# A change to a kernel

A Trainium2 kernel in Tile for eight cores. Each change is traced through the code before it is run; then its result is given, and at the end why.

## The inputs

From the reference program:

~~~python
kernel_name = 'mk_seq_preln_d1_jaxref_r4_848234'
_drawn_inputs = setup_float32
def setup_float32(seed: int=0):
    np.random.seed(seed)
    _w = jnp.asarray
    def _L0_attn_setup():
        import jax, jax.numpy as jnp
        import numpy as np
        N_EMBD = 256
        N_HEAD = 16
        HEAD_DIM = N_EMBD // N_HEAD
        LATENT_DIM = N_EMBD // 2
        B, T = (4, 512)
        key = jax.random.key(0)
        ks = jax.random.split(key, 5)
        def init(k, fan_in, fan_out):
            bound = 1.0 / np.sqrt(fan_in)
            return jax.random.uniform(k, (fan_in, fan_out), jnp.float32, -bound, bound)
        return {'x': jax.random.normal(ks[0], (B, T, N_EMBD), jnp.float32), 'Wc_down': init(ks[1], N_EMBD, LATENT_DIM), 'Wq_up': init(ks[2], LATENT_DIM, N_EMBD), 'Wkv_up': init(ks[3], LATENT_DIM, 2 * HEAD_DIM), 'Wc_proj': init(ks[4], N_EMBD, N_EMBD)}
    _L0_attn_in = _L0_attn_setup()
    def _L0_ffn_setup():
        import jax, jax.numpy as jnp
        import numpy as np
        B, S, N_EMBD = (4, 1024, 256)
        HIDDEN = 4 * N_EMBD
        M_BITS_FC = 3
        M_BITS_PROJ = 3
        BLOCK_K = 32
        def block_quant(v, m_bits, bk):
            *lead, K = v.shape
            vb = v.reshape(*lead, K // bk, bk)
            amax = jnp.max(jnp.abs(vb), axis=-1, keepdims=True)
            tiny = jnp.asarray(2.0 ** (-126), v.dtype)
            e = jnp.floor(jnp.log2(jnp.maximum(amax, tiny)))
            scale = jnp.exp2(e - m_bits)
            q = jnp.round(vb / scale) * scale
            q = vb + jax.lax.stop_gradient(q - vb)
            return q.reshape(v.shape)
        def lowprec_linear(x, w, b, m_bits, bk):
            xq = block_quant(x, m_bits, bk)
            wq = block_quant(w, m_bits, bk)
            return jnp.einsum('bsk,nk->bsn', xq, wq) + b
        key = jax.random.key(0)
        k0, k1, k2 = jax.random.split(key, 3)
        x = jax.random.normal(k0, (B, S, N_EMBD), jnp.float32)
        w_fc = jax.random.normal(k1, (HIDDEN, N_EMBD), jnp.float32) * (1.0 / np.sqrt(N_EMBD))
        b_fc = jnp.zeros((HIDDEN,), jnp.float32)
        w_proj = jax.random.normal(k2, (N_EMBD, HIDDEN), jnp.float32) * (1.0 / np.sqrt(HIDDEN))
        b_proj = jnp.zeros((N_EMBD,), jnp.float32)
        return {'x': x, 'w_fc': w_fc, 'b_fc': b_fc, 'w_proj': w_proj, 'b_proj': b_proj}
    _L0_ffn_in = _L0_ffn_setup()
    _d = {'L0_attn_x': _L0_attn_in['x'], 'L0_attn_Wc_down': _L0_attn_in['Wc_down'], 'L0_attn_Wq_up': _L0_attn_in['Wq_up'], 'L0_attn_Wkv_up': _L0_attn_in['Wkv_up'], 'L0_attn_Wc_proj': _L0_attn_in['Wc_proj'], 'L0_ffn_w_fc': _L0_ffn_in['w_fc'], 'L0_ffn_b_fc': _L0_ffn_in['b_fc'], 'L0_ffn_w_proj': _L0_ffn_in['w_proj'], 'L0_ffn_b_proj': _L0_ffn_in['b_proj']}
    _x0 = _d['L0_attn_x']
    _d['L0_attn_x'] = jax.random.normal(jax.random.fold_in(jax.random.key(0), 1), (8, 1024, 256), dtype=_x0.dtype)
    del _x0
    return _d
def setup_float32(seed=0):
    import zlib
    import numpy as np
    out = dict(_drawn_inputs(seed))
    spreads = {'L0_ffn_b_fc': (0.0, 0.1), 'L0_ffn_b_proj': (0.0, 0.1)}
    factors = {}
    for name, (base, spread) in spreads.items():
        noise = np.random.default_rng([zlib.crc32(name.encode()), seed]).standard_normal(out[name].shape)
        drawn = base * np.exp(spread * noise) if base else spread * noise
        out[name] = jnp.asarray(drawn.astype(out[name].dtype))
    for name, factor in factors.items():
        out[name] = (out[name] * factor).astype(out[name].dtype)
    return out
def setup_inputs():
    return {k: jnp.asarray(v).astype(jnp.bfloat16) for k, v in setup_float32(0).items()}
~~~

## The kernel

This version passes the check below.

~~~python
from concourse import mybir
from concourse.masks import make_identity
F32 = mybir.dt.float32
BF = mybir.dt.bfloat16
I32 = mybir.dt.int32
ACT = mybir.ActivationFunctionType
ALU = mybir.AluOpType
AX = mybir.AxisListType
T = 1024
C = 256
NT = 8
H = 16
HID = 1024
def input_shard_spec():
    return {"L0_attn_x": (("core_a", "core_b", "hbm"), None, None)}
def kernel(tc, ins, outs):
    nc = tc.nc
    V, S, G, PE = nc.vector, nc.scalar, nc.gpsimd, nc.tensor
    x = ins["L0_attn_x"][0]
    wc, wq, wkv, wp = (ins["L0_attn_" + n] for n in ("Wc_down", "Wq_up", "Wkv_up", "Wc_proj"))
    wfc, bfc, wpr, bpr = (ins["L0_ffn_" + n] for n in ("w_fc", "b_fc", "w_proj", "b_proj"))
    out = outs[0]
    with (
        tc.sbuf_pool(name="const", bufs=1) as cst,
        tc.sbuf_pool(name="work", bufs=2) as wk,
        tc.sbuf_pool(name="prob", bufs=6) as pp,
        tc.psum_pool(name="big", bufs=2) as psb,
        tc.psum_pool(name="avp", bufs=1) as psa,
        tc.psum_pool(name="misc", bufs=3) as psm,
    ):
        x_sb = cst.tile([128, NT, C], BF, name="x_sb")
        xr = x.rearrange("(i p) c -> p i c", p=128)
        nc.sync.dma_start(out=x_sb[:, 0:1], in_=xr[:, 0:1])
        wc_sb = cst.tile([128, 2, 128], BF, name="wc_sb")
        nc.scalar.dma_start(out=wc_sb[:], in_=wc[:, :].rearrange("(k p) l -> p k l", p=128))
        wq_sb = cst.tile([128, 256], BF, name="wq_sb")
        nc.scalar.dma_start(out=wq_sb[:], in_=wq[:, :])
        wkv_sb = cst.tile([128, 32], BF, name="wkv_sb")
        nc.sync.dma_start(out=wkv_sb[:], in_=wkv[:, :])
        nc.sync.dma_start(out=x_sb[:, 1:4], in_=xr[:, 1:4])
        nc.sync.dma_start(out=x_sb[:, 4:8], in_=xr[:, 4:8])
        wp_sb = cst.tile([128, 2, 256], BF, name="wp_sb")
        nc.scalar.dma_start(out=wp_sb[:], in_=wp[:, :].rearrange("(k p) c -> p k c", p=128))
        wfc_sb = cst.tile([128, 8, 256], BF, name="wfc_sb")
        nc.sync.dma_start(out=wfc_sb[:], in_=wfc[:, :].rearrange("(n p) k -> p n k", p=128))
        wpr_sb = cst.tile([128, 2, 1024], BF, name="wpr_sb")
        nc.sync.dma_start(out=wpr_sb[:], in_=wpr[:, :].rearrange("(n p) k -> p n k", p=128))
        bfc_sb = cst.tile([1, HID], BF, name="bfc_sb")
        nc.scalar.dma_start(out=bfc_sb[:], in_=bfc[:].unsqueeze(0))
        bpr_sb = cst.tile([128, C], BF, name="bpr_sb")
        nc.scalar.dma_start(out=bpr_sb[:], in_=bpr[:].unsqueeze(0).to_broadcast([128, C]))
        idn = cst.tile([128, 128], BF, name="idn")
        make_identity(nc, idn[:])
        nidn = cst.tile([128, 128], BF, name="nidn")
        V.tensor_scalar(nidn[:], idn[:], -1.0, None, op0=ALU.mult)
        ones = cst.tile([1, 128], BF, name="ones")
        V.memset(ones[:], 1.0)
        sel = cst.tile([1, 4, 32], BF, name="sel")
        V.memset(sel[:], 0.0)
        V.memset(sel[:, :, 16:17], 1.0)
        wq_pad = cst.tile([128, 16, 32], BF, name="wq_pad")
        V.memset(wq_pad[:], 0.0)
        V.tensor_copy(wq_pad[:, :, 0:16], wq_sb[:].rearrange("p (h d) -> p h d", d=16))
        wk_pad = cst.tile([128, 4, 32], BF, name="wk_pad")
        V.memset(wk_pad[:], 0.0)
        V.tensor_copy(wk_pad[:, :, 0:16], wkv_sb[:, 0:16].unsqueeze(1).to_broadcast([128, 4, 16]))
        qT = cst.tile([128, NT, 4, 128], BF, name="qT")
        kT = cst.tile([128, NT, 128], BF, name="kT")
        v_ext = cst.tile([128, NT, 17], BF, name="v_ext")
        V.memset(v_ext[:, :, 16:17], 1.0)
        latT = cst.tile([128, NT, 128], BF, name="latT")
        obuf = cst.tile([128, NT, C], BF, name="obuf")
        every = cst.tile([128, 8, NT, C], BF, name="every")
        def rstd_of(mv, n, tag):
            v = wk.tile([128, n], F32, name=f"v{tag}")
            V.tensor_scalar(v[:], mv[:, :, 1], 1e-5, None, op0=ALU.add)
            sh = wk.tile([128, n], I32, name=f"sh{tag}")
            V.tensor_scalar(sh[:], v[:].bitcast(I32), 1, None, op0=ALU.logical_shift_right)
            y0 = wk.tile([128, n], I32, name=f"y0{tag}")
            V.tensor_scalar(y0[:], sh[:], -1.0, float(0x5F3759DF), op0=ALU.mult, op1=ALU.add)
            w = y0[:].bitcast(F32)
            for it, c in enumerate((3.0, 12.0, 768.0)):
                t = wk.tile([128, n], F32, name=f"t{it}{tag}")
                V.tensor_tensor(out=t[:], in0=w, in1=w, op=ALU.mult)
                V.tensor_tensor(out=t[:], in0=t[:], in1=v[:], op=ALU.mult)
                w2 = wk.tile([128, n], F32, name=f"w{it}{tag}")
                V.scalar_tensor_tensor(out=w2[:], in0=t[:], scalar=c, in1=w, op0=ALU.subtract, op1=ALU.mult)
                w = w2[:]
            r = wk.tile([128, n], F32, name=f"r{tag}")
            V.tensor_scalar(r[:], w, -1.0 / 8192.0, None, op0=ALU.mult)
            return r
        def magic(am, n, tag):
            e = wk.tile([128, n], I32, name=f"e{tag}")
            V.tensor_scalar(e[:], am.bitcast(I32), 0x7F800000, None, op0=ALU.bitwise_and)
            cm = wk.tile([128, n], BF, name=f"cm{tag}")
            V.tensor_scalar(cm[:], e[:].bitcast(F32), 2.0 ** -126, 24.0, op0=ALU.max, op1=ALU.mult)
            return cm
        def quantT(ps, z, cm, b0, nb):
            for b in range(nb):
                o = ps[:, b * 128:(b + 1) * 128]
                PE.matmul(o, lhsT=z[:, (b0 + b) * 128:(b0 + b + 1) * 128], rhs=idn[:], start=True, stop=False, skip_group_check=True)
                for q in range(4):
                    PE.matmul(o[32 * q:32 * q + 32, :], lhsT=cm[:, 4 * (b0 + b) + q:4 * (b0 + b) + q + 1].to_broadcast([128, 32]),
                              rhs=nidn[:], start=False, stop=True, skip_group_check=True, tile_position=(0, 32 * q))
        def qkv(i):
            st = wk.tile([128, 6], F32, name="st1")
            V.bn_stats(out=st[:], in_=x_sb[:, i])
            mv = wk.tile([128, 1, 2], F32, name="mv1")
            V.bn_aggr(out=mv[:, 0], in_=st[:])
            r = rstd_of(mv, 1, "l1")
            xn = wk.tile([128, C], BF, name="xn")
            V.tensor_scalar(xn[:], x_sb[:, i], mv[:, 0, 0:1], r[:], op0=ALU.subtract, op1=ALU.mult)
            tp = psm.tile([128, 2, 128], BF, name="tp", tag="m")
            for k in range(2):
                PE.transpose(tp[:, k], xn[:, k * 128:(k + 1) * 128], idn[:])
            xnT = wk.tile([128, 2, 128], BF, name="xnT")
            V.tensor_copy(xnT[:], tp[:])
            lp = psm.tile([128, 128], F32, name="lp", tag="m")
            for k in range(2):
                PE.matmul(lp[:], lhsT=wc_sb[:, k], rhs=xnT[:, k], start=(k == 0), stop=(k == 1))
            V.tensor_copy(latT[:, i], lp[:])
            kp = psm.tile([128, 256], F32, name="kp", tag="m")
            PE.matmul(kp[:, 0:128], lhsT=wk_pad[:].rearrange("p g d -> p (g d)"), rhs=latT[:, i], start=True, stop=False)
            PE.matmul(kp[:, 0:128], lhsT=sel[:].rearrange("p g d -> p (g d)"), rhs=ones[:], start=False, stop=True)
            V.tensor_copy(kT[:, i], kp[:, 0:128])
            vp = psm.tile([128, 16], F32, name="vp", tag="m")
            PE.matmul(vp[:], lhsT=latT[:, i], rhs=wkv_sb[:, 16:32], start=True, stop=True)
            V.tensor_copy(v_ext[:, i, 0:16], vp[:])
            qp = psm.tile([128, 4, 128], F32, name="qp", tag="m")
            for a in range(4):
                PE.matmul(qp[:, a], lhsT=wq_pad[:, 4 * a:4 * a + 4].rearrange("p g d -> p (g d)"), rhs=latT[:, i], start=True, stop=True)
            V.tensor_copy(qT[:, i], qp[:])
        w1T = cst.tile([128, 2, HID], BF, name="w1T")
        w2T = cst.tile([128, 8, C], BF, name="w2T")
        def quant_weights():
            for (w, nr, nk, dst) in ((wfc_sb, 8, 256, w1T), (wpr_sb, 2, 1024, w2T)):
                nb = nk // 32
                for r in range(nr):
                    am = wk.tile([128, nb], F32, name=f"wam{nk}")
                    V.tensor_reduce(am[:], w[:, r].rearrange("p (b k) -> p b k", k=32), axis=AX.X, op=ALU.max, apply_absolute_value=True)
                    cm = magic(am[:], nb, f"w{nk}")
                    z = wk.tile([128, nk], BF, name=f"wz{nk}")
                    G.tensor_tensor(out=z[:].rearrange("p (b k) -> p b k", k=32), in0=w[:, r].rearrange("p (b k) -> p b k", k=32),
                                    in1=cm[:].unsqueeze(2).to_broadcast([128, nb, 32]), op=ALU.add)
                    for b0 in range(0, nk // 128, 4):
                        nbk = min(4, nk // 128)
                        ps = psm.tile([128, nbk * 128], F32, name="wps", tag="m")
                        quantT(ps[:], z[:], cm, b0, nbk)
                        V.tensor_copy(dst[:, b0:b0 + nbk, r * 128:(r + 1) * 128], ps[:].rearrange("p (b n) -> p b n", n=128))
        def attn(i):
            av = psa.tile([128, H, 17], F32, name="av")
            first = True
            js = [i] + list(range(i))
            for j in js:
                for half in range(2):
                    sp = psb.tile([128, 2, 512], F32, name="sp", tag="b")
                    for gb in range(2):
                        g = 2 * half + gb
                        PE.matmul(sp[:, gb], lhsT=kT[32 * g:32 * g + 17, j], rhs=qT[32 * g:32 * g + 17, i], start=True, stop=True,
                                  tile_position=(32 * g, 0))
                    p = pp.tile([128, 2, 4, 128], BF, name="p")
                    S.activation(p[:].rearrange("p g a t -> p (g a t)"), sp[:].rearrange("p g n -> p (g n)"), ACT.Exp, scale=0.25)
                    if j == i:
                        pf = p[:].rearrange("p g a t -> p (g a) t")
                        G.affine_select(out=pf, in_=pf, pattern=[[0, 8], [1, 128]], compare_op=ALU.is_ge, fill=0.0, base=0, channel_multiplier=-1)
                    for gb in range(2):
                        for a in range(4):
                            h = 4 * a + 2 * half + gb
                            PE.matmul(av[:, h], lhsT=p[:, gb, a], rhs=v_ext[:, j], start=first, stop=(j == js[-1]), skip_group_check=True)
                            first = False
            return av
        def mid(i, av):
            rc = wk.tile([128, H], F32, name="rc")
            V.reciprocal(rc[:], av[:, :, 16])
            y = wk.tile([128, H, 16], BF, name="y")
            V.tensor_tensor(out=y[:], in0=av[:, :, 0:16], in1=rc[:].unsqueeze(2).to_broadcast([128, H, 16]), op=ALU.mult)
            yf = y[:].rearrange("p h d -> p (h d)")
            tp = psm.tile([128, 2, 128], BF, name="tpy", tag="m")
            for k in range(2):
                PE.transpose(tp[:, k], yf[:, k * 128:(k + 1) * 128], idn[:])
            yT = wk.tile([128, 2, 128], BF, name="yT")
            V.tensor_copy(yT[:], tp[:])
            op = psm.tile([128, C], F32, name="op", tag="m")
            for k in range(2):
                PE.matmul(op[:], lhsT=yT[:, k], rhs=wp_sb[:, k], start=(k == 0), stop=(k == 1))
            x1 = wk.tile([128, C], F32, name="x1", bufs=8)
            V.tensor_tensor(out=x1[:], in0=op[:], in1=x_sb[:, i], op=ALU.add)
            st = wk.tile([128, 6], F32, name="st2")
            V.bn_stats(out=st[:], in_=x1[:])
            mv = wk.tile([128, 1, 2], F32, name="mv2")
            V.bn_aggr(out=mv[:, 0], in_=st[:])
            r = rstd_of(mv, 1, "l2")
            xc = wk.tile([128, C], F32, name="xc")
            V.tensor_scalar(xc[:], x1[:], mv[:, 0, 0:1], r[:], op0=ALU.subtract, op1=ALU.mult)
            am = wk.tile([128, 8], F32, name="am1")
            V.tensor_reduce(am[:], xc[:].rearrange("p (b k) -> p b k", k=32), axis=AX.X, op=ALU.max, apply_absolute_value=True)
            cm = magic(am[:], 8, "x")
            z = wk.tile([128, C], BF, name="zx")
            G.tensor_tensor(out=z[:].rearrange("p (b k) -> p b k", k=32), in0=xc[:].rearrange("p (b k) -> p b k", k=32),
                            in1=cm[:].unsqueeze(2).to_broadcast([128, 8, 32]), op=ALU.add)
            ps = psm.tile([128, 256], F32, name="xqp", tag="m")
            quantT(ps[:], z[:], cm, 0, 2)
            xqT = wk.tile([128, 2, 128], BF, name="xqT", bufs=8)
            V.tensor_copy(xqT[:], ps[:].rearrange("p (k t) -> p k t", k=2))
            x1b = wk.tile([128, C], F32, name="x1b", bufs=8)
            G.tensor_tensor(out=x1b[:], in0=x1[:], in1=bpr_sb[:], op=ALU.add)
            return x1b, xqT
        def ffn(i, x1b, xqT):
            hp = psb.tile([128, 2, 512], F32, name="hp", tag="b")
            for nh in range(2):
                PE.matmul(hp[:, nh], lhsT=ones[:], rhs=bfc_sb[:, nh * 512:(nh + 1) * 512], start=True, stop=False)
                for k in range(2):
                    PE.matmul(hp[:, nh], lhsT=xqT[:, k], rhs=w1T[:, k, nh * 512:(nh + 1) * 512], start=False, stop=(k == 1))
            hs = wk.tile([128, HID], F32, name="hs", bufs=3)
            S.activation(hs[:], hp[:].rearrange("p a n -> p (a n)"), ACT.Gelu)
            am = wk.tile([128, 32], F32, name="am2")
            hb = hs[:].rearrange("p (b k) -> p b k", k=32)
            V.tensor_reduce(am[:], hb, axis=AX.X, op=ALU.max, apply_absolute_value=True)
            cm = magic(am[:], 32, "h")
            z = wk.tile([128, HID], BF, name="zh")
            G.tensor_tensor(out=z[:].rearrange("p (b k) -> p b k", k=32), in0=hb, in1=cm[:].unsqueeze(2).to_broadcast([128, 32, 32]), op=ALU.add)
            hqT = wk.tile([128, 8, 128], BF, name="hqT")
            for b0 in (0, 4):
                ps = psm.tile([128, 512], F32, name="hqp", tag="m")
                quantT(ps[:], z[:], cm, b0, 4)
                V.tensor_copy(hqT[:, b0:b0 + 4], ps[:].rearrange("p (k t) -> p k t", k=4))
            fp = psm.tile([128, C], F32, name="fp", tag="m")
            for n in range(8):
                PE.matmul(fp[:], lhsT=hqT[:, n], rhs=w2T[:, n], start=(n == 0), stop=(n == 7))
            V.tensor_tensor(out=obuf[:, i], in0=fp[:], in1=x1b[:], op=ALU.add)
        qkv(0)
        avs = {}
        pend = []
        for i in range(NT):
            av = attn(i)
            if i + 1 < NT:
                qkv(i + 1)
            if i == 0:
                quant_weights()
            pend.append((i, *mid(i, av)))
            if i in (3, 6, 7):
                for args in pend:
                    ffn(*args)
                pend = []
        with tc.collective(replica_groups=[list(range(8))], shared_outs=[every[:]], sems=1) as cc:
            (recv,) = cc.sems
            cc.remote_dma_broadcast_einops(every[:].rearrange("p r i c -> p r (i c)"), obuf[:].rearrange("p i c -> p (i c)"), remote_sem=recv, repeat="R p f -> S p R f")
            cc.wait_inc(recv, 16, acquire=[every[:]])
        nc.sync.dma_start(out=out[:, :, :].rearrange("r (i p) c -> p r i c", p=128), in_=every[:])
~~~

## The check

Each version is built for the chip and then run in the instruction-level simulator with its race detector on. The run must end, and the outputs must be finite and agree with the reference within bounds. A version can fail by a data race, a semaphore race, a deadlock, NaN or inf, wrong values, a read of memory that it has not written, or a refusal by the build. The simulator fills memory that was never written with NaN and refuses most reads of bytes that still belong to an earlier tile. Tile gives a tile its slot at its first write; tiles of one tag take their slots in the order in which the code first writes them, while other ready work may be reordered; a deadlock over slots is found when the kernel is built.

## Change 1, to the kernel above

~~~diff
--- before.py
+++ after.py
@@ -51,8 +51,8 @@
         nc.scalar.dma_start(out=bpr_sb[:], in_=bpr[:].unsqueeze(0).to_broadcast([128, C]))
         idn = cst.tile([128, 128], BF, name="idn")
         make_identity(nc, idn[:])
-        nidn = cst.tile([128, 128], BF, name="nidn")
-        V.tensor_scalar(nidn[:], idn[:], -1.0, None, op0=ALU.mult)
+        prm = cst.tile([128, 32, 4], BF, name="prm")
+        V.tensor_copy(prm[:], idn[:].rearrange("p (b k) -> p k b", b=4))
         ones = cst.tile([1, 128], BF, name="ones")
         V.memset(ones[:], 1.0)
         sel = cst.tile([1, 4, 32], BF, name="sel")
@@ -95,96 +95,111 @@
             cm = wk.tile([128, n], BF, name=f"cm{tag}")
             V.tensor_scalar(cm[:], e[:].bitcast(F32), 2.0 ** -126, 24.0, op0=ALU.max, op1=ALU.mult)
             return cm
-        def quantT(ps, z, cm, b0, nb):
-            for b in range(nb):
-                o = ps[:, b * 128:(b + 1) * 128]
-                PE.matmul(o, lhsT=z[:, (b0 + b) * 128:(b0 + b + 1) * 128], rhs=idn[:], start=True, stop=False, skip_group_check=True)
-                for q in range(4):
-                    PE.matmul(o[32 * q:32 * q + 32, :], lhsT=cm[:, 4 * (b0 + b) + q:4 * (b0 + b) + q + 1].to_broadcast([128, 32]),
-                              rhs=nidn[:], start=False, stop=True, skip_group_check=True, tile_position=(0, 32 * q))
-        def qkv(i):
+        def q_z(eng, z, v, cm, nh):
+            eng.tensor_tensor(out=z.rearrange("p (h k b) -> p h k b", k=32, b=4), in0=v.rearrange("p (h b k) -> p h k b", b=4, k=32),
+                              in1=cm.rearrange("p (h b) -> p h b", b=4).unsqueeze(2).to_broadcast([128, nh, 32, 4]), op=ALU.add)
+        def q_sub(eng, z, cm, nh):
+            zv = z.rearrange("p (h k b) -> p h k b", k=32, b=4)
+            eng.tensor_tensor(out=zv, in0=zv, in1=cm.rearrange("p (h b) -> p h b", b=4).unsqueeze(2).to_broadcast([128, nh, 32, 4]), op=ALU.subtract)
+        def ln1(i):
             st = wk.tile([128, 6], F32, name="st1")
             V.bn_stats(out=st[:], in_=x_sb[:, i])
             mv = wk.tile([128, 1, 2], F32, name="mv1")
             V.bn_aggr(out=mv[:, 0], in_=st[:])
             r = rstd_of(mv, 1, "l1")
-            xn = wk.tile([128, C], BF, name="xn")
+            xn = wk.tile([128, C], BF, name="xn", bufs=4)
             V.tensor_scalar(xn[:], x_sb[:, i], mv[:, 0, 0:1], r[:], op0=ALU.subtract, op1=ALU.mult)
+            return xn
+        def qkv(i, lat, cp):
+            xn = ln1(i)
+            yield 3 * lat
             tp = psm.tile([128, 2, 128], BF, name="tp", tag="m")
             for k in range(2):
                 PE.transpose(tp[:, k], xn[:, k * 128:(k + 1) * 128], idn[:])
             xnT = wk.tile([128, 2, 128], BF, name="xnT")
             V.tensor_copy(xnT[:], tp[:])
+            yield lat
             lp = psm.tile([128, 128], F32, name="lp", tag="m")
             for k in range(2):
                 PE.matmul(lp[:], lhsT=wc_sb[:, k], rhs=xnT[:, k], start=(k == 0), stop=(k == 1))
             V.tensor_copy(latT[:, i], lp[:])
-            kp = psm.tile([128, 256], F32, name="kp", tag="m")
-            PE.matmul(kp[:, 0:128], lhsT=wk_pad[:].rearrange("p g d -> p (g d)"), rhs=latT[:, i], start=True, stop=False)
-            PE.matmul(kp[:, 0:128], lhsT=sel[:].rearrange("p g d -> p (g d)"), rhs=ones[:], start=False, stop=True)
-            V.tensor_copy(kT[:, i], kp[:, 0:128])
-            vp = psm.tile([128, 16], F32, name="vp", tag="m")
-            PE.matmul(vp[:], lhsT=latT[:, i], rhs=wkv_sb[:, 16:32], start=True, stop=True)
-            V.tensor_copy(v_ext[:, i, 0:16], vp[:])
+            yield lat
+            kp = psm.tile([128, 512], F32, name="kp", tag="m")
+            PE.matmul(kp[:, 0:128], lhsT=wk_pad[:].rearrange("p g d -> p (g d)"), rhs=latT[:, i], start=True, stop=False, skip_group_check=True)
+            PE.matmul(kp[:, 0:128], lhsT=sel[:].rearrange("p g d -> p (g d)"), rhs=ones[:], start=False, stop=True, skip_group_check=True)
+            PE.matmul(kp[:, 128:144], lhsT=latT[:, i], rhs=wkv_sb[:, 16:32], start=False, stop=True, skip_group_check=True)
             qp = psm.tile([128, 4, 128], F32, name="qp", tag="m")
             for a in range(4):
                 PE.matmul(qp[:, a], lhsT=wq_pad[:, 4 * a:4 * a + 4].rearrange("p g d -> p (g d)"), rhs=latT[:, i], start=True, stop=True)
-            V.tensor_copy(qT[:, i], qp[:])
+            cp(kT[:, i], kp[:, 0:128])
+            V.tensor_copy(v_ext[:, i, 0:16], kp[:, 128:144])
+            cp(qT[:, i], qp[:])
         w1T = cst.tile([128, 2, HID], BF, name="w1T")
         w2T = cst.tile([128, 8, C], BF, name="w2T")
+        bfc_p = cst.tile([1, 8, 32, 4], BF, name="bfc_p")
         def quant_weights():
-            for (w, nr, nk, dst) in ((wfc_sb, 8, 256, w1T), (wpr_sb, 2, 1024, w2T)):
-                nb = nk // 32
-                for r in range(nr):
-                    am = wk.tile([128, nb], F32, name=f"wam{nk}")
-                    V.tensor_reduce(am[:], w[:, r].rearrange("p (b k) -> p b k", k=32), axis=AX.X, op=ALU.max, apply_absolute_value=True)
-                    cm = magic(am[:], nb, f"w{nk}")
-                    z = wk.tile([128, nk], BF, name=f"wz{nk}")
-                    G.tensor_tensor(out=z[:].rearrange("p (b k) -> p b k", k=32), in0=w[:, r].rearrange("p (b k) -> p b k", k=32),
-                                    in1=cm[:].unsqueeze(2).to_broadcast([128, nb, 32]), op=ALU.add)
-                    for b0 in range(0, nk // 128, 4):
-                        nbk = min(4, nk // 128)
-                        ps = psm.tile([128, nbk * 128], F32, name="wps", tag="m")
-                        quantT(ps[:], z[:], cm, b0, nbk)
-                        V.tensor_copy(dst[:, b0:b0 + nbk, r * 128:(r + 1) * 128], ps[:].rearrange("p (b n) -> p b n", n=128))
-        def attn(i):
-            av = psa.tile([128, H, 17], F32, name="av")
-            first = True
-            js = [i] + list(range(i))
-            for j in js:
-                for half in range(2):
-                    sp = psb.tile([128, 2, 512], F32, name="sp", tag="b")
-                    for gb in range(2):
-                        g = 2 * half + gb
-                        PE.matmul(sp[:, gb], lhsT=kT[32 * g:32 * g + 17, j], rhs=qT[32 * g:32 * g + 17, i], start=True, stop=True,
-                                  tile_position=(32 * g, 0))
-                    p = pp.tile([128, 2, 4, 128], BF, name="p")
-                    S.activation(p[:].rearrange("p g a t -> p (g a t)"), sp[:].rearrange("p g n -> p (g n)"), ACT.Exp, scale=0.25)
-                    if j == i:
-                        pf = p[:].rearrange("p g a t -> p (g a) t")
-                        G.affine_select(out=pf, in_=pf, pattern=[[0, 8], [1, 128]], compare_op=ALU.is_ge, fill=0.0, base=0, channel_multiplier=-1)
-                    for gb in range(2):
-                        for a in range(4):
-                            h = 4 * a + 2 * half + gb
-                            PE.matmul(av[:, h], lhsT=p[:, gb, a], rhs=v_ext[:, j], start=first, stop=(j == js[-1]), skip_group_check=True)
-                            first = False
-            return av
+            G.tensor_copy(bfc_p[:], bfc_sb[:].rearrange("p (h b k) -> p h k b", b=4, k=32))
+            w1f = wfc_sb[:].rearrange("p n k -> p (n k)")
+            w2f = wpr_sb[:].rearrange("p n k -> p (n k)")
+            for part in range(4):
+                w = (w1f if part < 2 else w2f)[:, (part % 2) * 1024:(part % 2 + 1) * 1024]
+                am = wk.tile([128, 32], F32, name="wam")
+                V.tensor_reduce(am[:], w.rearrange("p (b k) -> p b k", k=32), axis=AX.X, op=ALU.max, apply_absolute_value=True)
+                cm = magic(am[:], 32, "w")
+                z = wk.tile([128, 1024], BF, name="wz")
+                q_z(G, z[:], w, cm[:], 8)
+                yield 3
+                q_sub(V, z[:], cm[:], 8)
+                yield 2
+                ps = psm.tile([128, 8, 128], BF, name="wps", tag="m")
+                if part < 2:
+                    for r in range(4):
+                        for k in range(2):
+                            PE.transpose(ps[:, r * 2 + k], z[:, r * 256 + k * 128:r * 256 + (k + 1) * 128], prm[:].rearrange("p k b -> p (k b)"))
+                    V.tensor_copy(w1T[:, :, part * 512:(part + 1) * 512].rearrange("p k (r n) -> p r k n", n=128), ps[:].rearrange("p (r k) n -> p r k n", k=2))
+                else:
+                    for r in range(8):
+                        PE.transpose(ps[:, r], z[:, r * 128:(r + 1) * 128], idn[:])
+                    V.tensor_copy(w2T[:, :, (part - 2) * 128:(part - 1) * 128], ps[:])
+                yield 1
+        def scores(ch):
+            i, j, half = ch
+            sp = psb.tile([128, 2, 512], F32, name="sp", tag="b")
+            for gb in range(2):
+                g = 2 * half + gb
+                PE.matmul(sp[:, gb], lhsT=kT[32 * g:32 * g + 17, j], rhs=qT[32 * g:32 * g + 17, i], start=True, stop=True,
+                          tile_position=(32 * g, 0))
+            return sp
+        def expo(ch, sp):
+            i, j, half = ch
+            p = pp.tile([128, 2, 4, 128], BF, name="p")
+            S.activation(p[:].rearrange("p g a t -> p (g a t)"), sp[:].rearrange("p g n -> p (g n)"), ACT.Exp, scale=0.25)
+            if j == i:
+                pf = p[:].rearrange("p g a t -> p (g a) t")
+                G.affine_select(out=pf, in_=pf, pattern=[[0, 8], [1, 128]], compare_op=ALU.is_ge, fill=0.0, base=0, channel_multiplier=-1)
+            return p
+        x1bs, xqTs = {}, {}
         def mid(i, av):
             rc = wk.tile([128, H], F32, name="rc")
             V.reciprocal(rc[:], av[:, :, 16])
             y = wk.tile([128, H, 16], BF, name="y")
             V.tensor_tensor(out=y[:], in0=av[:, :, 0:16], in1=rc[:].unsqueeze(2).to_broadcast([128, H, 16]), op=ALU.mult)
             yf = y[:].rearrange("p h d -> p (h d)")
+            yield 1
             tp = psm.tile([128, 2, 128], BF, name="tpy", tag="m")
             for k in range(2):
                 PE.transpose(tp[:, k], yf[:, k * 128:(k + 1) * 128], idn[:])
             yT = wk.tile([128, 2, 128], BF, name="yT")
             V.tensor_copy(yT[:], tp[:])
+            yield 1
             op = psm.tile([128, C], F32, name="op", tag="m")
             for k in range(2):
                 PE.matmul(op[:], lhsT=yT[:, k], rhs=wp_sb[:, k], start=(k == 0), stop=(k == 1))
-            x1 = wk.tile([128, C], F32, name="x1", bufs=8)
+            x1 = wk.tile([128, C], F32, name="x1")
             V.tensor_tensor(out=x1[:], in0=op[:], in1=x_sb[:, i], op=ALU.add)
+            x1b = wk.tile([128, C], F32, name="x1b", bufs=8)
+            G.tensor_tensor(out=x1b[:], in0=x1[:], in1=bpr_sb[:], op=ALU.add)
+            x1bs[i] = x1b
             st = wk.tile([128, 6], F32, name="st2")
             V.bn_stats(out=st[:], in_=x1[:])
             mv = wk.tile([128, 1, 2], F32, name="mv2")
@@ -196,54 +211,133 @@
             V.tensor_reduce(am[:], xc[:].rearrange("p (b k) -> p b k", k=32), axis=AX.X, op=ALU.max, apply_absolute_value=True)
             cm = magic(am[:], 8, "x")
             z = wk.tile([128, C], BF, name="zx")
-            G.tensor_tensor(out=z[:].rearrange("p (b k) -> p b k", k=32), in0=xc[:].rearrange("p (b k) -> p b k", k=32),
-                            in1=cm[:].unsqueeze(2).to_broadcast([128, 8, 32]), op=ALU.add)
-            ps = psm.tile([128, 256], F32, name="xqp", tag="m")
-            quantT(ps[:], z[:], cm, 0, 2)
+            q_z(G, z[:], xc[:], cm[:], 2)
+            q_sub(V, z[:], cm[:], 2)
+            yield 7
+            ps = psm.tile([128, 2, 128], BF, name="xqp", tag="m")
+            for k in range(2):
+                PE.transpose(ps[:, k], z[:, k * 128:(k + 1) * 128], idn[:])
             xqT = wk.tile([128, 2, 128], BF, name="xqT", bufs=8)
-            V.tensor_copy(xqT[:], ps[:].rearrange("p (k t) -> p k t", k=2))
-            x1b = wk.tile([128, C], F32, name="x1b", bufs=8)
-            G.tensor_tensor(out=x1b[:], in0=x1[:], in1=bpr_sb[:], op=ALU.add)
-            return x1b, xqT
-        def ffn(i, x1b, xqT):
+            V.tensor_copy(xqT[:], ps[:])
+            xqTs[i] = xqT
+        def ffn1(i):
             hp = psb.tile([128, 2, 512], F32, name="hp", tag="b")
+            bf = bfc_p[:].rearrange("p h k b -> p (h k b)")
             for nh in range(2):
-                PE.matmul(hp[:, nh], lhsT=ones[:], rhs=bfc_sb[:, nh * 512:(nh + 1) * 512], start=True, stop=False)
+                PE.matmul(hp[:, nh], lhsT=ones[:], rhs=bf[:, nh * 512:(nh + 1) * 512], start=True, stop=False)
                 for k in range(2):
-                    PE.matmul(hp[:, nh], lhsT=xqT[:, k], rhs=w1T[:, k, nh * 512:(nh + 1) * 512], start=False, stop=(k == 1))
+                    PE.matmul(hp[:, nh], lhsT=xqTs[i][:, k], rhs=w1T[:, k, nh * 512:(nh + 1) * 512], start=False, stop=(k == 1))
+            return hp
+        def gelu(i, hp):
             hs = wk.tile([128, HID], F32, name="hs", bufs=3)
             S.activation(hs[:], hp[:].rearrange("p a n -> p (a n)"), ACT.Gelu)
+            return hs
+        def ffn2(i, hs):
+            hv = hs[:].rearrange("p (h k b) -> p h b k", k=32, b=4)
             am = wk.tile([128, 32], F32, name="am2")
-            hb = hs[:].rearrange("p (b k) -> p b k", k=32)
-            V.tensor_reduce(am[:], hb, axis=AX.X, op=ALU.max, apply_absolute_value=True)
+            V.tensor_reduce(am[:].rearrange("p (h b) -> p h b", b=4), hv, axis=AX.X, op=ALU.max, apply_absolute_value=True)
             cm = magic(am[:], 32, "h")
             z = wk.tile([128, HID], BF, name="zh")
-            G.tensor_tensor(out=z[:].rearrange("p (b k) -> p b k", k=32), in0=hb, in1=cm[:].unsqueeze(2).to_broadcast([128, 32, 32]), op=ALU.add)
+            cb = cm[:].rearrange("p (h b) -> p h b", b=4).unsqueeze(2).to_broadcast([128, 8, 32, 4])
+            zv = z[:].rearrange("p (h k b) -> p h k b", k=32, b=4)
+            G.tensor_tensor(out=zv, in0=hs[:].rearrange("p (h k b) -> p h k b", k=32, b=4), in1=cb, op=ALU.add)
+            V.tensor_tensor(out=zv, in0=zv, in1=cb, op=ALU.subtract)
+            yield 6
+            ps = psm.tile([128, 8, 128], BF, name="hqp", tag="m")
+            for b in range(8):
+                PE.transpose(ps[:, b], z[:, b * 128:(b + 1) * 128], idn[:])
             hqT = wk.tile([128, 8, 128], BF, name="hqT")
-            for b0 in (0, 4):
-                ps = psm.tile([128, 512], F32, name="hqp", tag="m")
-                quantT(ps[:], z[:], cm, b0, 4)
-                V.tensor_copy(hqT[:, b0:b0 + 4], ps[:].rearrange("p (k t) -> p k t", k=4))
+            V.tensor_copy(hqT[:], ps[:])
+            yield 2
             fp = psm.tile([128, C], F32, name="fp", tag="m")
             for n in range(8):
                 PE.matmul(fp[:], lhsT=hqT[:, n], rhs=w2T[:, n], start=(n == 0), stop=(n == 7))
-            V.tensor_tensor(out=obuf[:, i], in0=fp[:], in1=x1b[:], op=ALU.add)
-        qkv(0)
-        avs = {}
-        pend = []
+            V.tensor_tensor(out=obuf[:, i], in0=fp[:], in1=x1bs[i][:], op=ALU.add)
+            cc.remote_dma_broadcast_einops(every[:, :, i], obuf[:, i], remote_sem=cc.sems[i], repeat="R p f -> S p R f")
+            cc.wait_inc(cc.sems[i], 16, acquire=[every[:, :, i]])
+            nc.sync.dma_start(out=out[:, i * 128:(i + 1) * 128, :].rearrange("r p c -> p r c"), in_=every[:, :, i])
+        chunks = []
         for i in range(NT):
-            av = attn(i)
-            if i + 1 < NT:
-                qkv(i + 1)
-            if i == 0:
-                quant_weights()
-            pend.append((i, *mid(i, av)))
-            if i in (3, 6, 7):
-                for args in pend:
-                    ffn(*args)
-                pend = []
-        with tc.collective(replica_groups=[list(range(8))], shared_outs=[every[:]], sems=1) as cc:
-            (recv,) = cc.sems
-            cc.remote_dma_broadcast_einops(every[:].rearrange("p r i c -> p r (i c)"), obuf[:].rearrange("p i c -> p (i c)"), remote_sem=recv, repeat="R p f -> S p R f")
-            cc.wait_inc(recv, 16, acquire=[every[:]])
-        nc.sync.dma_start(out=out[:, :, :].rearrange("r (i p) c -> p r i c", p=128), in_=every[:])
+            ex = [("e", i, j, h) for j in [i] + list(range(i)) for h in range(2)]
+            if i == 6:
+                ex = ex[:8] + [("g", k) for k in range(5)] + ex[8:]
+            chunks += ex
+        chunks += [("g", 5), ("g", 6), ("g", 7)]
+        with (
+            tc.collective(replica_groups=[list(range(8))], shared_outs=[every[:]], sems=8) as cc,
+            tc.manual_schedule(engines={mybir.EngineType.PE, mybir.EngineType.Activation}),
+        ):
+            def drain(g):
+                for _ in g:
+                    pass
+            drain(qkv(0, 1, S.copy))
+            drain(qkv(1, 1, S.copy))
+            bg = []
+            gens = {}
+            def start(key, wake, g):
+                gens[key] = g
+                bg.append([wake, g])
+            def force(key):
+                g = gens[key]
+                for e in list(bg):
+                    if e[1] is g:
+                        drain(g)
+                        bg.remove(e)
+            for i in range(2, NT):
+                start(i, max(0, i * (i - 1) - 2), qkv(i, 1, V.tensor_copy))
+            start("w", 6, quant_weights())
+            psums, avs, pend = {}, {}, {}
+            def emit_pe(n):
+                ch = chunks[n]
+                if ch[0] == "e" and ch[1] > 1:
+                    force(ch[1])
+                if ch[0] == "g":
+                    force("w")
+                psums[n] = scores(ch[1:]) if ch[0] == "e" else ffn1(ch[1])
+            def emit_av(ch, p):
+                i, j, half = ch
+                if (j, half) == (i, 0):
+                    avs[i] = psa.tile([128, H, 17], F32, name="av")
+                av = avs[i]
+                last = (j, half) == ((i - 1 if i else 0), 1)
+                for gb in range(2):
+                    for a in range(4):
+                        h = 4 * a + 2 * half + gb
+                        PE.matmul(av[:, h], lhsT=p[:, gb, a], rhs=v_ext[:, j], start=((j, half, gb, a) == (i, 0, 0, 0)), stop=last, skip_group_check=True)
+                if last:
+                    bg.append([t + 1, mid(i, av)])
+            LA = 2
+            t = 0
+            avq = []
+            need = {}
+            def run_bg():
+                for e in list(bg):
+                    if e[0] <= t:
+                        try:
+                            e[0] = t + next(e[1])
+                        except StopIteration:
+                            bg.remove(e)
+            for n in range(LA):
+                emit_pe(n)
+            n = 0
+            while n < len(chunks) or bg or avq:
+                if n < len(chunks):
+                    ch = chunks[n]
+                    if ch[0] == "e":
+                        p = expo(ch[1:], psums.pop(n))
+                        avq.append((t + (2 if ch[1] == ch[2] else 0), ch[1:], p))
+                    else:
+                        bg.append([t, ffn2(ch[1], gelu(ch[1], psums.pop(n)))])
+                    if n + LA < len(chunks):
+                        nx = chunks[n + LA]
+                        while nx[0] == "g" and nx[1] not in xqTs:
+                            while avq:
+                                emit_av(*avq.pop(0)[1:])
+                            t += 1
+                            run_bg()
+                        emit_pe(n + LA)
+                    n += 1
+                while avq and avq[0][0] <= t:
+                    emit_av(*avq.pop(0)[1:])
+                run_bg()
+                t += 1
~~~

### Trace

1. The hunks in order.
 - `nidn` goes; `prm` [128,32,4] BF comes.
 - `quantT` goes; `q_z` and `q_sub` (add magic, subtract magic, permuted layout) come.
 - `qkv` becomes a generator; `vp` moves into `kp[:, 128:144]`; `xn` gets bufs=4; `cp` selects S or V.
 - `quant_weights` becomes four 1024-wide parts, with `bfc_p` for the bias.
 - `attn` splits into `scores`, `expo`, `emit_av`.
 - `mid` becomes a generator; `x1` drops to 2 buffers.
 - `ffn` splits into `ffn1`, `gelu`, `ffn2`; `ffn2` sends, waits and stores per tile with `cc.sems[i]`.
 - A driver under `tc.manual_schedule` for PE and Activation issues everything, inside a collective with 8 semaphores.

2. Quantisation. `cm` is 24·2^e = 1.5·2^(e+4). A bf16 value there has step 2^(e+4-7) = 2^(e-3), the reference scale. The add rounds once to bf16; the subtraction in `q_sub` leaves a small multiple of that step, exact in bf16. The old code made the same difference in PSUM. Closed.

3. Do the permutations cancel? `q_z` puts source h*128+b*32+k at h*128+k*4+b. For `xc` and `w1f` this permutes the contraction index identically, so the product is unchanged. `prm[p,k,b] = idn[p, b*32+k]`, so `in.T @ prm` puts weight row b*32+k in column k*4+b: the hidden axis of `w1T` is permuted. `bfc_p[h,k,b]` takes `bfc[h*128+b*32+k]`, matching. In `ffn2`, `hv` reads "(h k b)" as h b k and reduces over k, one true 32-block per result; `cb` is indexed h, b. `w2f` goes through `q_z` with the same contraction order and is transposed with `idn`. The hidden orders agree.

4. Weight indices. Part 1 covers `w1f[:, 1024:2048]`, rows r=4..7, into `w1T[:, :, 512:1024]`; `ps[:, r*2+k]` matches "(r k)". Part 3 covers the second 1024 of `w2f`, into `w2T[:, :, 128:256]`. All halves are written. `prm` as the transpose operand fits the Trainium skill's statement that a PE transpose is `in.T @ identity`; it does not say what happens with a non-identity permutation, so a residual doubt stays.

5. Operand shapes. The `q_z` patterns have free dims h, k, b: three. The Trainium skill gives the tensor-tensor form three 3-D patterns, with partitions counted apart, so three fit. The `w1T` copy has r, k, n: three. All G operands (`xc`, `wfc_sb`, `hs`, `cm`, `bfc_sb` among them) are in SBUF. Transposes write BF into BF tiles; `[128,8,128]` BF is 2048 bytes, one bank. Banks: psb 2×2, psa 1, psm 3, total 8. Legal.

6. `kp` shared by K and V. The first matmul has `start=True` with M=128, so it clears the bits of the whole bank on all four quadrants. `sel` adds to columns 0:128. The V matmul into 128:144 has `start=False` and finds clear bits, so it overwrites, as the Trainium skill states for PSUM. Copies come after both and cover only written columns. S and V reading one bank are serialised by Tile's bank tracking. Closed.

7. The driver's first trips. t=0: `expo(0,0,0)` due at 2, scores of (1,1,0). t=2: `av(0,0,0)` emitted. t=3: `av(0,0,1)` is last, so `mid(0)` is queued for 4. t=4: `emit_pe(6)` forces `qkv(2)`; then `av(1,1,0)` is emitted before `run_bg` emits `mid(0)`'s `V.reciprocal`. Does the single `avp` slot deadlock? The PE write of av(1) waits for the release of av(0), which needs only V's reciprocal and multiply. Those depend on av(0) matmuls already earlier on PE, and V is not manually ordered. `rc` and `y` have free slots. PE stalls and proceeds.

8. `psb`: chunks n and n+1 hold the two slots; `expo(n)` or `gelu` is emitted before `emit_pe(n+2)`, so S frees the slot PE wants. `prob` has 6 slots; diagonal chunks wait two ticks, holding about four. `misc`: each section between yields writes and evacuates its own tiles, at most `kp` and `qp` together. Evacuations need no later PE work. Closed.

9. The run g0..g4 in i=6. `ffn2(2)` writes `zh` two ticks after `ffn2(0)`, but `zh` has two slots and the transposes of z(0) are emitted six ticks after it. So G's z(2) waits. Does PE or S wait on that z(2) before reaching the transposes? `gelu(3)` needs hs(0) and `gelu(4)` needs hs(1), both read out by G with the first two `zh` slots. No gelu needs hs(2) until g5, after the transposes of z(0). PE between the emission of z(2) and that point does scores and av only. `hqT` has two slots: fp(k) at t+8 is emitted ahead of the transposes of k+2 in the list. Closed.

10. The middle and end. `qkv(i)` wakes at i(i-1)-2 and is finished or forced by emission of chunk i(i+1). `zx(2)` at t=14 follows z(0)'s transposes at 13. `force("w")` precedes every `ffn1`, so `w1T`, `w2T`, `bfc_p` are written. `xqTs` is waited for by the `nx` loop: for g7, all exponentials are issued, `avq` is flushed, `mid(7)` is queued and runs to its end. `x1` with 2 slots is read only in its own section; `x1b` has 8. The last loop empties `bg`.

11. av flags: `start` is true only at (i, 0, 0, 0), the first matmul of the tile; the other heads find clear bits and overwrite, later j accumulate. `last` is (i-1, 1), or (0, 1) for i=0, matching js order. Closed.

12. Collective. Broadcast i writes `every[:, :, i]` once, on its own semaphore, with one wait of 16 as before per broadcast. The store reads that slice after `acquire=[every[:, :, i]]`. Slices of different i are disjoint bytes, and `obuf[:, i]` is written before its send. Does a wait block across cores? Every core sends i before waiting i in code order. How the builder places the wait on a queue is not printed, which is a residual hang risk, not evidence.

13. Weighing. No certain fault was found. The riskiest new access is the av(1) write emitted ahead of `mid(0)`'s reads of the one `avp` slot; it closes because `V.reciprocal(rc[:], av[:, :, 16])` depends only on PE work already issued. Residual doubts are the permuted transpose and the waits inside the open collective. The forecast is a pass.

Verdict before the run: it passes the check (chance of passing: 77 in 100).

### Result

The version passed the check.

## Why change 1 passed

A near version read memory that it had not written, or went out of bounds:

~~~text
concourse.bass_interp.WorkerFailure: Worker process crashed during simulation: 1 (exit code 1), 2 (exit code 1), 3 (exit code 1), 4 (exit code 1), 5 (exit code 1), 6 (exit code 1), 7 (exit code 1), 8 (exit code 1)
Worker 1 raised RuntimeError: Attempt to read data for sbuf tensor kT_151 (id: 22) accessed memory that's uninitialized
(The other workers' errors are in this exception's `raised`, and on stderr.)
~~~

From that version to this one:

~~~diff
--- before.py
+++ after.py
@@ -274,10 +274,24 @@
             drain(qkv(1, 1, S.copy))
             bg = []
+            gens = {}
+            def start(key, wake, g):
+                gens[key] = g
+                bg.append([wake, g])
+            def force(key):
+                g = gens[key]
+                for e in list(bg):
+                    if e[1] is g:
+                        drain(g)
+                        bg.remove(e)
             for i in range(2, NT):
-                bg.append([max(0, i * (i + 1) - 10), qkv(i, 1, V.tensor_copy)])
-            bg.append([4, quant_weights()])
+                start(i, max(0, i * (i - 1) - 2), qkv(i, 1, V.tensor_copy))
+            start("w", 6, quant_weights())
             psums, avs, pend = {}, {}, {}
             def emit_pe(n):
                 ch = chunks[n]
+                if ch[0] == "e" and ch[1] > 1:
+                    force(ch[1])
+                if ch[0] == "g":
+                    force("w")
                 psums[n] = scores(ch[1:]) if ch[0] == "e" else ffn1(ch[1])
             def emit_av(ch, p):
~~~

The risky place is the driver's first read of each `kT[:, i]` and `qT[:, i]`. Tile i starts at chunk i(i+1) up to tile 6, and `emit_pe(n + LA)` issues its scores two ticks earlier, so tile 2's chunk 6 is issued at t=4.

The background `qkv(2, 1, V.tensor_copy)` wakes at 0 under both formulas: `i * (i + 1) - 10` is -4, clamped, and `i * (i - 1) - 2` is 0. Its sections run at t=0, 3, 4 and 5, and `cp(kT[:, i], kp[:, 0:128])` is in the one at t=5. At t=4 `emit_pe` also comes before `run_bg`.

Without a guard, the scores of chunk 6 are therefore written in the code before `kT[:, 2]`, and Tile's dependencies follow code order. The near version's message names `kT_151` as uninitialized. It gives no slice, but the same count leaves only index 2: in that version too, tiles 3 to 7 write kT before their scores (tile 3 at t=7, against 10).

In this version `force(ch[1])` drains the generator before `scores` is called. For tiles 3 to 7 the new wake already finishes in time (tile 3: kT at 9, scores at 10). Likewise `force("w")` finds the weights done by about t=30, against the first `ffn1` at t=48. The deciding rule comes from the code and the message: a read must follow its write in program order.

On a chip. No chip run of this version is shown, and a pass in the simulator leaves that open.

The trace in hindsight. The forecast was right. Step 7's "forces `qkv(2)`" at t=4 and step 10's "finished or forced" decide it, though neither counts that `qkv(2)` would otherwise reach kT only at t=5; step 13 ranked the `avp` slot as riskiest instead.

Step 10's chunk i(i+1) is tile i's first chunk only up to tile 6: the five g chunks move tile 7's first chunk to 61, and chunk 56 belongs to tile 6. The step still holds, since `qkv(7)` is finished at t=45, before either chunk is issued.

Step 4's doubt about `prm` is settled for the simulator only. Step 12's doubt on where the wait sits falls away: `cc.wait_inc` holds no engine by default, and later accesses of `every[:, :, i]` wait.

To carry over. When straight-line emission becomes generators woken by tick counts, compare for the first tile the tick at which each producer section is emitted with the tick of its first consumer, including the order inside one tick, and look for a forced drain before the read.
